# A change to a kernel

A Trainium2 kernel in Tile for eight cores. Each change is traced through the code before it is run; then its result is given, and at the end why.

## The inputs

From the reference program:

~~~python
kernel_name = 'mk_decoder_preln_d1_seqx_r8_4354c8'
~~~

The reference program's inputs, by name, type and shape, before any split over the cores:

~~~text
x: bfloat16 [4, 256, 256]
ctx_1024: bfloat16 [4, 256, 128]
L0_attn_w_atten: bfloat16 [768, 256]
L0_attn_w_proj: bfloat16 [256, 256]
L0_xattn_Wq: bfloat16 [128, 128]
L0_xattn_bq: bfloat16 [128]
L0_xattn_Wk: bfloat16 [128, 128]
L0_xattn_bk: bfloat16 [128]
L0_ffn_W_up: bfloat16 [1024, 256]
L0_ffn_W_gate: bfloat16 [1024, 256]
L0_ffn_W_down: bfloat16 [256, 1024]
~~~

## The kernel

This version passes the check below.

~~~python
import numpy as np
import ml_dtypes
import concourse.bass as bass
from concourse import mybir
from concourse.replica_groups import get_cc_xor_peer_info
BF = mybir.dt.bfloat16
F32 = mybir.dt.float32
I16 = mybir.dt.int16
A = mybir.AluOpType
ACT = mybir.ActivationFunctionType
X = mybir.AxisListType.X
ET = mybir.EngineType
NEG = -1.0e30
def input_shard_spec():
    b = ("core_a", "core_b")
    c = b + ("hbm",)
    return {
        "x": (b, None, None),
        "ctx_1024": (b, None, None),
        "L0_ffn_W_up": (c, None),
        "L0_ffn_W_gate": (c, None),
        "L0_ffn_W_down": (None, c),
    }
def _consts():
    p = np.arange(128)
    theta = 10000.0 ** (-(2.0 * (p % 8)) / 16.0)
    ang = theta[:, None] * np.arange(256)[None, :]
    rope = np.concatenate([np.cos(ang), np.sin(ang)], axis=1)
    mb = np.where(np.arange(129)[None, :] > 2 * (p % 64)[:, None] + 1, NEG, 0.0)
    pm = ((p // 8) % 4)[:, None] == np.arange(4)[None, :]
    b = ml_dtypes.bfloat16
    return mb.astype(b), rope.astype(b), pm.astype(np.float32)
def kernel(tc, ins, outs):
    nc = tc.nc
    out = outs[0]
    mb_np, rope_np, pm_np = _consts()
    mb_d = nc.inline_tensor(mb_np, name="k_mask")
    rope_d = nc.inline_tensor(rope_np, name="k_rope")
    pm_d = nc.inline_tensor(pm_np, name="k_parity")
    with (
        tc.sbuf_pool(name="sb", bufs=1) as sb,
        tc.psum_pool(name="psW", bufs=1) as psW,
        tc.psum_pool(name="psA", bufs=3) as psA,
        tc.psum_pool(name="psS", bufs=4) as psS,
        tc.manual_schedule(engines={ET.PE, ET.Activation, ET.DVE, ET.Pool, ET.SP}),
    ):
        def bank(name, shape, dt=F32):
            return psA.tile(shape, dt, name=name, tag="m")
        def sbank(name, shape, dt=F32):
            return psS.tile(shape, dt, name=name, tag="s")
        T = lambda name, shape, dt=BF: sb.tile(shape, dt, name=name)
        mm = nc.tensor.matmul
        trn = nc.tensor.transpose
        ts, tt, stt = nc.vector.tensor_scalar, nc.vector.tensor_tensor, nc.vector.scalar_tensor_tensor
        act = nc.scalar.activation
        vcopy, scopy, pcopy = nc.vector.tensor_copy, nc.scalar.copy, nc.gpsimd.tensor_copy
        x_sb = T("x_sb", [128, 2, 256])
        ctx = T("ctx", [128, 2, 128])
        wq = T("wq", [128, 128])
        wk = T("wk", [128, 128])
        wT = T("wT", [128, 2, 768])
        wpT = T("wpT", [128, 2, 256])
        rope_t = T("rope_t", [128, 512])
        bq = T("bq", [128, 1])
        pm = T("pm", [128, 4], F32)
        mb = T("mb", [128, 129])
        wp = T("wp", [128, 2, 256])
        ws = T("ws", [128, 3, 256])
        wsT = [T(f"wsT{m}", [128, 2, 128] if m < 2 else [128, 256]) for m in range(3)]
        ffn = [ins["L0_ffn_W_up"], ins["L0_ffn_W_gate"], ins["L0_ffn_W_down"]]
        nc.sync.dma_start(out=x_sb[:, 0, :], in_=ins["x"][0, 0:128, :])
        nc.scalar.dma_start(out=x_sb[:, 1, :], in_=ins["x"][0, 128:256, :])
        nc.scalar.preload_act_table_set("natural_log_exp_and_others")
        nc.scalar.dma_start(out=ctx[:], in_=ins["ctx_1024"][0].rearrange("(a p) d -> p a d", p=128))
        for m in range(2):
            nc.scalar.dma_start(out=ws[:, m, :], in_=ffn[m][:, :])
        nc.sync.dma_start_transpose(out=wT[:], in_=ins["L0_attn_w_atten"][:, :])
        for m in range(3):
            nc.sync.dma_start_transpose(out=wsT[m][:], in_=ffn[m][:, :])
        wsrc = T("wsrc", [128, 512])
        eps = T("eps", [128, 1], F32)
        nc.vector.memset(wsrc[:], 0.0)
        nc.vector.memset(eps[:], 1e-5)
        onec = T("onec", [128, 1])
        ones = T("ones", [128, 128], F32)
        part = T("part", [128, 4], F32)
        nc.vector.memset(part[:], 0.0)
        nc.vector.memset(onec[:], 1.0)
        nc.vector.memset(ones[:], 1.0)
        every = T("every", [128, 8, 256])
        nc.vector.memset(every[:, 1:8, :], 0.0)
        ident = T("ident", [128, 128])
        nc.gpsimd.memset(ident[:], 0.0)
        nc.gpsimd.affine_select(out=ident[:], in_=ident[:], compare_op=A.not_equal, fill=1.0, base=0, pattern=[[-1, 128]], channel_multiplier=1)
        nc.gpsimd.dma_start(out=ws[:, 2, :].rearrange("p (a e) -> p a e", a=2), in_=ffn[2].rearrange("(a p) e -> p a e", p=128))
        nc.gpsimd.dma_start(out=rope_t[:], in_=rope_d[:, :])
        nc.gpsimd.dma_start(out=wq[:], in_=ins["L0_xattn_Wq"][:, :])
        nc.gpsimd.dma_start(out=wk[:], in_=ins["L0_xattn_Wk"][:, :])
        nc.gpsimd.dma_start(out=bq[:], in_=ins["L0_xattn_bq"].rearrange("(p o) -> p o", o=1))
        nc.gpsimd.dma_start(out=pm[:], in_=pm_d[:, :])
        nc.gpsimd.dma_start(out=mb[:], in_=mb_d[:, :])
        nc.gpsimd.dma_start(out=wp[:], in_=ins["L0_attn_w_proj"].rearrange("(a p) d -> p a d", p=128))
        h_po = nc.gpsimd.snap(nc.gpsimd.partition_id() % 2)
        cosk, sink = rope_t[:, 0:256], rope_t[:, 256:512]
        vx = T("vx", [128, 2, 16, 17])
        XA = T("XA", [128, 2, 256])
        XI = T("XI", [128, 2, 256])
        RM = T("RM", [128, 2, 256])
        msk = T("msk", [128, 128])
        sel = T("sel", [128, 64])
        ropq = T("ropq", [128, 2, 128])
        pcopy(sel[:], ident[:, bass.ds(h_po, 64, 2)])
        for i in range(2):
            pcopy(ropq[:, i, :], rope_t[:, i * 256 : i * 256 + 256][:, bass.ds(h_po, 128, 2)])
        pcopy(msk[:], mb[:, bass.ds(1 - h_po, 128)])
        nc.gpsimd.memset(vx[:, :, :, 16:17], 1.0)
        nc.gpsimd.memset(XI[:], 0.0)
        for i in range(2):
            pcopy(XI[:, i, 128 * i : 128 * i + 128], ident[:])
        wb = [psW.tile([128, 512], F32, name="wb", tag="w")]
        def warm(n, w=512):
            for _ in range(n):
                mm(wb[0][:, 0:w], lhsT=wsrc[:, 0:128], rhs=wsrc[:, 0:w], start=True, stop=True)
        warm(3)
        h_pe = nc.tensor.snap(nc.tensor.partition_id() % 2)
        warm(5)
        st1 = T("st1", [128, 2, 6], F32)
        mv1 = T("mv1", [128, 2, 2], F32)
        rs1 = [T(f"rs1{i}", [128, 1], F32) for i in range(2)]
        xn = [T(f"xn{i}", [128, 256]) for i in range(2)]
        ctxT = T("ctxT", [128, 256], F32)
        g32 = T("g32", [128, 129], F32)
        t32 = T("t32", [128, 256], F32)
        xT = T("xT", [128, 2, 2, 128])
        for i in range(2):
            nc.vector.bn_stats(st1[:, i, :], x_sb[:, i, :])
            nc.vector.bn_aggr(mv1[:, i, :], st1[:, i, :])
            act(rs1[i][:], mv1[:, i, 1:2], ACT.Ln, bias=eps[:, 0:1])
            act(rs1[i][:], rs1[i][:], ACT.Exp, scale=-0.5)
        for i in range(2):
            ts(xn[i][:], x_sb[:, i, :], mv1[:, i, 0:1], rs1[i][:], op0=A.subtract, op1=A.mult)
        aw = T("aw", [128, 768])
        p_x = [bank(f"p_x{t}", [128, 2, 128], BF) for t in range(2)]
        p_ct = bank("p_ct", [128, 256], BF)
        def xtrans(t):
            for d in range(2):
                trn(p_x[t][:, d, :], xn[t][:, d * 128 : d * 128 + 128], ident[:])
        xtrans(0)
        scopy(xT[:, 0], p_x[0][:])
        xtrans(1)
        vcopy(xT[:, 1], p_x[1][:])
        for i in range(2):
            trn(p_ct[:, i * 128 : i * 128 + 128], ctx[:, i, :], ident[:])
        scopy(ctxT[:], p_ct[:])
        ts(aw[:].bitcast(I16), ws[:].rearrange("p a b -> p (a b)").bitcast(I16), 0x7FFF, None, op0=A.bitwise_and)
        qp = bank("p_q", [128, 2, 128])
        for e in range(2):
            for d in range(2):
                mm(qp[:, e, :].rearrange("p (t q) -> p t q", t=2), lhsT=wT[:, d, e:256:2], rhs=xT[:, :, d, bass.ds(h_pe, 64, 2)], start=(d == 0), stop=(d == 1))
        kp = bank("p_k", [128, 2, 256])
        for e in range(2):
            for d in range(2):
                mm(kp[:, e, :].rearrange("p (t q) -> p t q", t=2), lhsT=wT[:, d, 256 + e : 512 : 2], rhs=xT[:, :, d, :], start=(d == 0), stop=(d == 1))
        qs = T("qs", [128, 2, 128])
        ks = T("ks", [128, 2, 256])
        scopy(qs[:], qp[:])
        for e in range(2):
            scopy(ks[:, e, :], kp[:, e, :])
        asum = T("asum", [128, 3], F32)
        sums = T("sums", [128, 8, 4], F32)
        p_ab = sbank("p_ab", [128, 4])
        for m in range(3):
            for b in range(2):
                mm(p_ab[:, m : m + 1], lhsT=aw[:, m * 256 + b * 128 : m * 256 + b * 128 + 128], rhs=onec[:], start=(m == 0 and b == 0), stop=(m == 2 and b == 1), skip_group_check=True)
        vcopy(asum[:], p_ab[:, 0:3])
        vp = bank("p_v", [128, 2, 256])
        for t in range(2):
            for d in range(2):
                mm(vp[:, t, :], lhsT=xT[:, t, d, :], rhs=wT[:, d, 512:768], start=(d == 0), stop=(d == 1))
        p_tot = sbank("p_tot", [128, 4])
        mm(p_tot[:, 0:3], lhsT=ones[:], rhs=asum[:], start=True, stop=True)
        p_g = sbank("p_g", [128, 129])
        mm(p_g[:, 0:128], lhsT=wq[:], rhs=wk[:], start=True, stop=False, skip_group_check=True)
        mm(p_g[:, 128:129], lhsT=wk[:], rhs=bq[:], start=False, stop=True, skip_group_check=True)
        scopy(g32[:], p_g[:])
        qT = T("qT", [128, 2, 128])
        kT = T("kT", [128, 2, 256])
        qm = [T(f"qm{pr}", [128, 2, 2, 128]) for pr in range(2)]
        def rope(dst, src, c, s, n, nm):
            a, b = T("ra" + nm, [128, 2, n]), T("rb" + nm, [128, 2, n])
            tt(a[:], src[:], c.unsqueeze(1).to_broadcast([128, 2, n]), op=A.mult)
            tt(b[:], src[:], s.unsqueeze(1).to_broadcast([128, 2, n]), op=A.mult)
            if nm == "q":
                vcopy(part[:, 0:3], p_tot[:, 0:3])
            tt(dst[:, 0, :], a[:, 0, :], b[:, 1, :], op=A.subtract)
            tt(dst[:, 1, :], a[:, 1, :], b[:, 0, :], op=A.add)
        rope(qT, qs, ropq[:, 0, :], ropq[:, 1, :], 128, "q")
        with tc.collective(replica_groups=[list(range(8))], shared_outs=[sums[:]], sems=1) as cc:
            (recv,) = cc.sems
            cc.remote_dma_broadcast_einops(sums[:], part[:], remote_sem=recv, repeat="R p f -> S p R f")
            cc.wait_inc(recv, 16, acquire=[sums[:]])
        for a in range(2):
            act(qm[0][:, :, a, :], qT[:], ACT.Copy, scale=pm[:, a : a + 1])
        scopy(vx[:, :, :, 0:16], vp[:].rearrange("p t (h d) -> p t h d", d=16))
        p_wp = sbank("p_wp", [128, 2, 256], BF)
        for c in range(2):
            for n in range(2):
                trn(p_wp[:, c, n * 128 : n * 128 + 128], wp[:, n, c * 128 : c * 128 + 128], ident[:])
        scopy(wpT[:], p_wp[:])
        warm(1)
        p_t = bank("p_t", [128, 256])
        mm(p_t[:], lhsT=g32[:, 0:128], rhs=ctxT[:], start=True, stop=True)
        rope(kT, ks, cosk, sink, 256, "k")
        for a in range(2):
            ts(qm[1][:, :, a, :], qT[:], pm[:, 2 + a : 3 + a], None, op0=A.mult)
        ts(t32[:], p_t[:], g32[:, 128:129], None, op0=A.add)
        idr = ident[:, 0:64].unsqueeze(1).to_broadcast([128, 2, 64])
        a2 = lambda ap: ap.rearrange("p (a q) -> p a q", a=2)
        def s_mask(s):
            mm(a2(s[:, 0:256])[:, :, 0:64], lhsT=msk[:], rhs=idr, start=True, stop=False, skip_group_check=True)
            mm(a2(s[:, 256:384]), lhsT=msk[:], rhs=idr, start=False, stop=False, skip_group_check=True)
        def s_qk(pr, js, ss):
            for e in range(2):
                for j, s in zip(js, ss):
                    r = slice(32 * j, 32 * j + 32)
                    mm(a2(s[:, 0:256]), lhsT=kT[r, e, 0:128], rhs=qm[pr][r, e, :, :], start=False, stop=False, skip_group_check=True)
            for e in range(2):
                for j, s in zip(js, ss):
                    r = slice(32 * j, 32 * j + 32)
                    mm(a2(s[:, 256:384]), lhsT=kT[r, e, 128:256], rhs=qm[pr][r, e, :, 64:128], start=False, stop=(e == 1), skip_group_check=True)
        PT = [[T(f"PT{pr}{j}", [128, 384]) for j in range(4)] for pr in range(2)]
        def s_exp(pr, j, s):
            act(PT[pr][j][:], s[:], ACT.Exp, scale=0.25)
        S0 = [sbank("s", [128, 384]) for _ in range(4)]
        for s in S0:
            s_mask(s)
        warm(1)
        s_qk(0, range(4), S0)
        for j in range(4):
            s_exp(0, j, S0[j])
        en = bank("p_en", [128, 2, 256])
        for i in range(2):
            mm(en[:, i, :], lhsT=t32[:, i * 128 : i * 128 + 128], rhs=ctxT[:], start=True, stop=True)
        nmx = T("nmx", [128, 2], F32)
        ea = T("ea", [128, 2, 256])
        es = T("es", [128, 2], F32)
        er = T("er", [128, 2], F32)
        tot = T("tot", [128, 3], F32)
        scl = T("scl", [128, 3], F32)
        inv = T("inv", [128, 3], F32)
        sgd = T("sgd", [128, 1], F32)
        ti = T("ti", [128, 3, 256], I16)
        tw = [T("twug", [128, 512]), T("twd", [128, 256])]
        tug = T("tug", [128, 8, 2, 2, 128])
        td = T("td", [128, 8, 256])
        nc.vector.tensor_reduce(tot[:], sums[:, :, 0:3].rearrange("p r m -> p m r"), axis=X, op=A.add)
        ts(scl[:], tot[:], 1.0 / 262144.0, 1e-8, op0=A.mult, op1=A.add)
        nc.vector.reciprocal(inv[:], scl[:])
        def tern(m):
            src = wsT[m][:].rearrange("p c e -> p (c e)") if m < 2 else wsT[m][:]
            ts(ti[:, m, :], src, inv[:, m : m + 1], -1.0, op0=A.mult, op1=A.max)
        tern(0)
        tern(1)
        ts(tw[0][:], ti[:, 0:2, :].rearrange("p m f -> p (m f)"), 1.0, None, op0=A.min)
        nc.vector.tensor_reduce(nmx[:], en[:], axis=X, op=A.max, negate=True)
        tern(2)
        ts(tw[1][:], ti[:, 2, :], 1.0, None, op0=A.min)
        with tc.collective(replica_groups=[list(range(8))], shared_outs=[tug[:], td[:]], sems=2) as cc:
            cc.remote_dma_broadcast_einops(tug[:].rearrange("p r m c e -> p r (m c e)"), tw[0][:], remote_sem=cc.sems[0], repeat="R p f -> S p R f")
            cc.remote_dma_broadcast_einops(td[:], tw[1][:], remote_sem=cc.sems[1], repeat="R p f -> S p R f")
            cc.wait_inc(cc.sems[0], 16, acquire=[tug[:]])
            cc.wait_inc(cc.sems[1], 16, acquire=[td[:]])
        def s1(g):
            ss = [sbank("s", [128, 384]) for _ in range(2)]
            for s in ss:
                s_mask(s)
            s_qk(1, (2 * g, 2 * g + 1), ss)
            return ss
        yp = None
        def av(pr, j):
            for a in range(2):
                h = 4 * j + 2 * pr + a
                mm(yp[:, h, :], lhsT=PT[pr][j][:, a * 128 : a * 128 + 128], rhs=vx[:, 0, h, :], start=(pr == 0 and j == 0 and a == 0), stop=False, skip_group_check=True)
            for a in range(2):
                h = 4 * j + 2 * pr + a
                mm(yp[64:128, h, :], lhsT=PT[pr][j][:, 256 + a * 64 : 320 + a * 64], rhs=vx[:, 1, h, :], start=False, stop=(pr == 1 and j == 3 and a == 1), skip_group_check=True)
        wb[0] = psW.tile([128, 512], F32, name="wb3", tag="w")
        ss0 = s1(0)
        warm(1)
        for j in range(2):
            s_exp(1, j, ss0[j])
        p_xo = bank("p_xo", [128, 2, 128])
        for n in range(2):
            for t in range(2):
                mm(p_xo[:, n, t * 64 : t * 64 + 64], lhsT=x_sb[:, t, n * 128 : n * 128 + 128], rhs=sel[:], start=(n == 0 and t == 0), stop=(n == 1 and t == 1), skip_group_check=True)
        xoT = T("xoT", [128, 2, 128])
        vcopy(xoT[:], p_xo[:])
        yp = psW.tile([128, 16, 17], F32, name="p_y", tag="w")
        av(0, 0)
        av(0, 1)
        ss1 = s1(1)
        for i in range(2):
            act(ea[:, i, :], en[:, i, :], ACT.Exp, bias=nmx[:, i : i + 1], accum_out=es[:, i : i + 1])
        for j in range(2):
            s_exp(1, 2 + j, ss1[j])
        av(0, 2)
        av(0, 3)
        wb[0] = bank("wb2", [128, 512])
        warm(2)
        nc.vector.reciprocal(er[:], es[:])
        dg = T("dg", [128, 2, 128])
        for i in range(2):
            ts(dg[:, i, :], ident[:], er[:, i : i + 1], None, op0=A.mult)
        pat = bank("p_at", [128, 2, 256])
        for n in range(2):
            for m in range(2):
                mm(pat[:, n, m * 128 : m * 128 + 128], lhsT=ea[:, m, n * 128 : n * 128 + 128], rhs=dg[:, m, :], start=(n == 0 and m == 0), stop=(n == 1 and m == 1), skip_group_check=True)
        vcopy(XA[:], pat[:])
        accX = sbank("accX", [128, 256])
        accA = sbank("accA", [128, 256])
        av(1, 0)
        for n in range(2):
            mm(accX[:], lhsT=xoT[:, n, :], rhs=XI[:, n, :], start=(n == 0), stop=False, skip_group_check=True)
        av(1, 1)
        av(1, 2)
        p_m = bank("p_m", [128, 2, 256])
        for c in range(2):
            for n in range(2):
                mm(p_m[:, c, :], lhsT=wp[:, n, c * 128 : c * 128 + 128], rhs=XA[:, n, :], start=(n == 0), stop=(n == 1))
        scopy(RM[:], p_m[:])
        av(1, 3)
        yn = T("yn", [128, 256])
        yT = T("yT", [128, 2, 128])
        rl = T("rl", [128, 16], F32)
        def ynorm(c):
            hs = slice(c * 8, c * 8 + 8)
            nc.vector.reciprocal(rl[:, hs], yp[:, hs, 16])
            tt(yn[:, c * 128 : c * 128 + 128].rearrange("p (h d) -> p h d", d=16), yp[:, hs, 0:16], rl[:, hs].unsqueeze(2).to_broadcast([128, 8, 16]), op=A.mult)
        def ytrans(c):
            p = bank("p_yT", [128, 128], BF)
            trn(p[:], yn[:, c * 128 : c * 128 + 128], ident[:])
            vcopy(yT[:, c, :], p[:])
        def yproj(c):
            mm(accX[:], lhsT=yT[:, c, :], rhs=wpT[:, c, :], start=False, stop=(c == 1), skip_group_check=True)
        def yprojA(c):
            mm(accA[:], lhsT=yT[:, c, :], rhs=RM[:, c, :], start=False, stop=(c == 1), skip_group_check=True)
        ynorm(0)
        ytrans(0)
        for n in range(2):
            mm(accA[:], lhsT=xoT[:, n, :], rhs=XA[:, n, :], start=(n == 0), stop=False, skip_group_check=True)
        ynorm(1)
        yproj(0)
        ytrans(1)
        yprojA(0)
        yprojA(1)
        yproj(1)
        warm(1)
        def bn(src, nm):
            st = T("st" + nm, [128, 6], F32)
            mv = T("mv" + nm, [128, 2], F32)
            nc.vector.bn_stats(st[:], src)
            nc.vector.bn_aggr(mv[:], st[:])
            return mv
        def rstd(mv, nm):
            rs = T("rs" + nm, [128, 1], F32)
            act(rs[:], mv[:, 1:2], ACT.Ln, bias=eps[:, 0:1])
            act(rs[:], rs[:], ACT.Exp, scale=-0.5)
            return rs
        ok = T("ok", [128, 2, 16], F32)
        nok = T("nok", [128, 2], F32)
        okb = T("okb", [128, 16], F32)
        okj = T("okj", [128, 16], F32)
        oki = T("oki", [128, 1], mybir.dt.int32)
        nc.gpsimd.tensor_scalar(ok[:, 0, :], rl[:], 1e-30, None, op0=A.is_gt)
        nc.gpsimd.tensor_scalar(ok[:, 1, :], rl[:], 1e20, None, op0=A.is_lt)
        nc.gpsimd.tensor_tensor(okb[:], ok[:, 0, :], ok[:, 1, :], op=A.mult)
        p_ok = bank("p_ok", [128, 16])
        xAs = T("xAs", [128, 256], F32)
        jk = T("jk", [128, 256], F32)
        sv = T("sv", [128, 8], F32)
        c_ = lambda i: sv[:, i : i + 1]
        mv3 = T("mv3", [128, 2], F32)
        rs3 = T("rs3", [128, 1], F32)
        x2p = T("x2p", [128, 256], F32)
        x3 = T("x3", [128, 256])
        mv2 = bn(accX[:], "2")
        scopy(xAs[:], accA[:])
        mm(p_ok[:], lhsT=ones[:], rhs=okb[:], start=True, stop=True)
        rs2 = rstd(mv2, "2")
        mvA = bn(xAs[:], "A")
        act(okj[:], p_ok[:], ACT.Copy, accum_out=nok[:, 0:1])
        nc.gpsimd.tensor_scalar(c_(3), mv2[:, 1:2], 1e-5, None, op0=A.add)
        nc.gpsimd.tensor_tensor(c_(4), mvA[:, 1:2], rs2[:], op=A.mult)
        nc.gpsimd.tensor_scalar(c_(5), c_(4), 128.0, None, op0=A.mult)
        nc.gpsimd.tensor_copy(oki[:], nok[:, 0:1])
        stt(jk[:], xAs[:], mvA[:, 0:1], accX[:], op0=A.subtract, op1=A.mult, accum_out=c_(0))
        ts(c_(2), c_(0), c_(5), rs2[:, 0:1], op0=A.add, op1=A.mult)
        act(rs3[:], c_(2), ACT.Ln, scale=1.0 / 128.0, bias=c_(3))
        act(rs3[:], rs3[:], ACT.Exp, scale=-0.5)
        ts(mv3[:, 0:1], mvA[:, 0:1], rs2[:, 0:1], mv2[:, 0:1], op0=A.mult, op1=A.add)
        stt(x2p[:], xAs[:], rs2[:, 0:1], accX[:], op0=A.mult, op1=A.add)
        n_ok = nc.values_load(oki[0:1, 0:1], engines=(ET.PE, ET.Activation, ET.DVE), min_val=0, max_val=2048)
        tt(sgd[:], scl[:, 1:2], scl[:, 2:3], op=A.mult)
        ts(x3[:], x2p[:], mv3[:, 0:1], rs3[:, 0:1], op0=A.subtract, op1=A.mult)
        p3 = bank("p_x3", [128, 2, 128], BF)
        for d in range(2):
            trn(p3[:, d, :], x3[:, d * 128 : d * 128 + 128], ident[:])
        x3T = T("x3T", [128, 2, 128])
        vcopy(x3T[:], p3[:])
        m2 = T("m2", [128, 1], F32)
        x2 = T("x2", [128, 256], F32)
        nc.gpsimd.tensor_tensor(m2[:], mv2[:, 0:1], rs2[:], op=A.mult)
        nc.gpsimd.tensor_scalar(x2[:], x2p[:], m2[:, 0:1], None, op0=A.subtract)
        def redo():
            rmk = T("rmk", [128, 256])
            nc.vector.memset(rmk[0:64, 128:256], NEG)
            nc.vector.memset(rmk[64:128, 0:128], 0.0)
            vcopy(rmk[0:64, 0:128], msk[0:64, :])
            vcopy(rmk[64:128, 128:256], msk[64:128, :])
            y2 = psW.tile([128, 16, 17], F32, name="r_y", tag="w")
            sc = T("r_sc", [128, 256], F32)
            nm = T("r_nm", [128, 2], F32)
            P = T("r_P", [128, 256])
            Pt = T("r_Pt", [128, 2, 128])
            for h in range(16):
                j, pr, a = h // 4, h // 2 % 2, h % 2
                r = slice(32 * j, 32 * j + 32)
                s = sbank("r_s", [128, 256])
                mm(s[:], lhsT=ident[:], rhs=rmk[:], start=True, stop=False, skip_group_check=True)
                for e in range(2):
                    mm(s[:], lhsT=qm[pr][r, e, a, :], rhs=kT[r, e, :], start=False, stop=(e == 1), skip_group_check=True)
                scopy(sc[:], s[:])
                nc.vector.tensor_reduce(nm[:, 0:1], sc[:], axis=X, op=A.max, negate=True)
                ts(nm[:, 1:2], nm[:, 0:1], 0.25, None, op0=A.mult)
                act(P[:], sc[:], ACT.Exp, scale=0.25, bias=nm[:, 1:2])
                p = bank("r_p", [128, 2, 128], BF)
                for t in range(2):
                    trn(p[:, t, :], P[:, t * 128 : t * 128 + 128], ident[:])
                scopy(Pt[:], p[:])
                for t in range(2):
                    mm(y2[:, h, :], lhsT=Pt[:, t, :], rhs=vx[:, t, h, :], start=(h == 0 and t == 0), stop=(h == 15 and t == 1), skip_group_check=True)
            ys = T("r_ys", [128, 16, 17], F32)
            scopy(ys[:], y2[:])
            nc.vector.reciprocal(rl[:], ys[:, :, 16])
            tt(yn[:].rearrange("p (h d) -> p h d", d=16), ys[:, :, 0:16], rl[:].unsqueeze(2).to_broadcast([128, 16, 16]), op=A.mult)
            p = bank("r_p", [128, 2, 128], BF)
            for c in range(2):
                trn(p[:, c, :], yn[:, c * 128 : c * 128 + 128], ident[:])
            scopy(yT[:], p[:])
            x1s = T("r_x1", [128, 256], F32)
            for dst, w0, w1 in ((x1s, XI, wpT), (xAs, XA, RM)):
                acc = sbank("r_acc", [128, 256])
                for n in range(2):
                    mm(acc[:], lhsT=xoT[:, n, :], rhs=w0[:, n, :], start=(n == 0), stop=False, skip_group_check=True)
                for c in range(2):
                    mm(acc[:], lhsT=yT[:, c, :], rhs=w1[:, c, :], start=False, stop=(c == 1), skip_group_check=True)
                scopy(dst[:], acc[:])
            mvr = bn(x1s[:], "r2")
            rsr = rstd(mvr, "r2")
            stt(x2p[:], xAs[:], rsr[:, 0:1], x1s[:], op0=A.mult, op1=A.add)
            mr = T("r_m", [128, 1], F32)
            tt(mr[:], mvr[:, 0:1], rsr[:], op=A.mult)
            ts(x2[:], x2p[:], mr[:, 0:1], None, op0=A.subtract)
            mvq = bn(x2p[:], "r3")
            rsq = rstd(mvq, "r3")
            ts(x3[:], x2p[:], mvq[:, 0:1], rsq[:, 0:1], op0=A.subtract, op1=A.mult)
            p = bank("r_p", [128, 2, 128], BF)
            for d in range(2):
                trn(p[:, d, :], x3[:, d * 128 : d * 128 + 128], ident[:])
            scopy(x3T[:], p[:])
        with tc.If(n_ok != 2048, preferred_fallthrough_block=False, name="guard"):
            redo()
        hT = [T(f"hT{g}", [128, 2, 128]) for g in range(4)]
        sl_ = [T(f"silu{g}", [128, 2, 128]) for g in range(4)]
        po = psW.tile([128, 256], F32, name="p_o", tag="w")
        def down(g):
            for e in (2 * g, 2 * g + 1):
                mm(po[:], lhsT=hT[g][:, e % 2, :], rhs=td[:, e, :], start=(e == 0), stop=(e == 7))
        for g in range(4):
            u = [sbank("up", [128, 2, 128]), bank("gp", [128, 2, 128])]
            for k in range(2):
                for e in range(2):
                    for d in range(2):
                        mm(u[k][:, e, :], lhsT=tug[:, 2 * g + e, k, d, :], rhs=x3T[:, d, :], start=(d == 0), stop=(d == 1))
            act(sl_[g][:], u[0][:], ACT.Silu, scale=scl[:, 0:1])
            tt(hT[g][:], u[1][:], sl_[g][:], op=A.mult)
            if g > 1:
                down(g - 2)
        down(2)
        down(3)
        stt(every[:, 0, :], po[:], sgd[:, 0:1], x2[:], op0=A.mult, op1=A.add)
        with tc.collective(replica_groups=[list(range(8))], shared_outs=[every[:, 1:8, :]], sems=1) as cc:
            (recv,) = cc.sems
            for arm in tc.SwitchCoreId([ET.Pool], n=128):
                r = arm.logical % 8
                if r:
                    peer = get_cc_xor_peer_info(arm.logical, r, node_id_4=arm.node_id_4)
                    cc.remote_dma(every[:, r, :], every[:, 0, :], remote_sem=recv, pid=peer.peer_pid, routing_id=peer.peer_routing_id, dma_engine_mask=peer.peer_dma_mask)
                else:
                    cc.wait_entry_barrier(synchronizes=[every[:, 1:8, :]])
                    peers = [get_cc_xor_peer_info(arm.logical + k, k, node_id_4=arm.node_id_4) for k in range(1, 8)]
                    cc.wait_inc(recv, sum(p.peer_dma_mask.bit_count() for p in peers), acquire=[every[:, 1:8, :]])
        ev = every[:].rearrange("p (b h) d -> p b (h d)", h=2)
        ov = out[:, :, :].rearrange("b (p h) d -> p b (h d)", h=2)
        nc.sync.dma_start(out=ov[0:64], in_=ev[0:64])
        nc.scalar.dma_start(out=ov[64:128], in_=ev[64:128])
~~~

## The check

Each version is built for the chip and then run in the instruction-level simulator with its race detector on. The run must end, and the outputs must be finite and agree with the reference within bounds. A version can fail by a data race, a semaphore race, a deadlock, NaN or inf, wrong values, a read of memory that it has not written, or a refusal by the build. The simulator fills memory that was never written with NaN and refuses most reads of bytes that still belong to an earlier tile. Tile gives a tile its slot at its first write; tiles of one tag take their slots in the order in which the code first writes them, while other ready work may be reordered; a deadlock over slots is found when the kernel is built.

## Change 1, to the kernel above

~~~diff
--- before.py
+++ after.py
@@ -202,18 +202,13 @@
         for a in range(2):
             act(qm[0][:, :, a, :], qT[:], ACT.Copy, scale=pm[:, a : a + 1])
         scopy(vx[:, :, :, 0:16], vp[:].rearrange("p t (h d) -> p t h d", d=16))
-        p_wp = sbank("p_wp", [128, 2, 256], BF)
-        for c in range(2):
-            for n in range(2):
-                trn(p_wp[:, c, n * 128 : n * 128 + 128], wp[:, n, c * 128 : c * 128 + 128], ident[:])
-        scopy(wpT[:], p_wp[:])
         warm(1)
         p_t = bank("p_t", [128, 256])
         mm(p_t[:], lhsT=g32[:, 0:128], rhs=ctxT[:], start=True, stop=True)
         rope(kT, ks, cosk, sink, 256, "k")
         for a in range(2):
             ts(qm[1][:, :, a, :], qT[:], pm[:, 2 + a : 3 + a], None, op0=A.mult)
-        ts(t32[:], p_t[:], g32[:, 128:129], None, op0=A.add)
+        act(t32[:], p_t[:], ACT.Identity, bias=g32[:, 128:129])
         idr = ident[:, 0:64].unsqueeze(1).to_broadcast([128, 2, 64])
         a2 = lambda ap: ap.rearrange("p (a q) -> p a q", a=2)
         def s_mask(s):
@@ -239,8 +234,11 @@
         for j in range(4):
             s_exp(0, j, S0[j])
         en = bank("p_en", [128, 2, 256])
-        for i in range(2):
+        def escore(i):
             mm(en[:, i, :], lhsT=t32[:, i * 128 : i * 128 + 128], rhs=ctxT[:], start=True, stop=True)
+            nc.vector.tensor_reduce(nmx[:, i : i + 1], en[:, i, :], axis=X, op=A.max, negate=True)
+        def eexp(i):
+            act(ea[:, i, :], en[:, i, :], ACT.Exp, bias=nmx[:, i : i + 1], accum_out=es[:, i : i + 1])
         nmx = T("nmx", [128, 2], F32)
         ea = T("ea", [128, 2, 256])
         es = T("es", [128, 2], F32)
@@ -253,16 +251,24 @@
         tw = [T("twug", [128, 512]), T("twd", [128, 256])]
         tug = T("tug", [128, 8, 2, 2, 128])
         td = T("td", [128, 8, 256])
+        def tern(m):
+            src = wsT[m][:].rearrange("p c e -> p (c e)") if m < 2 else wsT[m][:]
+            ts(ti[:, m, :], src, inv[:, m : m + 1], -1.0, op0=A.mult, op1=A.max)
+        def s1(g):
+            ss = [sbank("s", [128, 384]) for _ in range(2)]
+            for s in ss:
+                s_mask(s)
+            s_qk(1, (2 * g, 2 * g + 1), ss)
+            return ss
+        escore(0)
+        ss0 = s1(0)
         nc.vector.tensor_reduce(tot[:], sums[:, :, 0:3].rearrange("p r m -> p m r"), axis=X, op=A.add)
         ts(scl[:], tot[:], 1.0 / 262144.0, 1e-8, op0=A.mult, op1=A.add)
         nc.vector.reciprocal(inv[:], scl[:])
-        def tern(m):
-            src = wsT[m][:].rearrange("p c e -> p (c e)") if m < 2 else wsT[m][:]
-            ts(ti[:, m, :], src, inv[:, m : m + 1], -1.0, op0=A.mult, op1=A.max)
         tern(0)
         tern(1)
         ts(tw[0][:], ti[:, 0:2, :].rearrange("p m f -> p (m f)"), 1.0, None, op0=A.min)
-        nc.vector.tensor_reduce(nmx[:], en[:], axis=X, op=A.max, negate=True)
+        escore(1)
         tern(2)
         ts(tw[1][:], ti[:, 2, :], 1.0, None, op0=A.min)
         with tc.collective(replica_groups=[list(range(8))], shared_outs=[tug[:], td[:]], sems=2) as cc:
@@ -270,12 +276,6 @@
             cc.remote_dma_broadcast_einops(td[:], tw[1][:], remote_sem=cc.sems[1], repeat="R p f -> S p R f")
             cc.wait_inc(cc.sems[0], 16, acquire=[tug[:]])
             cc.wait_inc(cc.sems[1], 16, acquire=[td[:]])
-        def s1(g):
-            ss = [sbank("s", [128, 384]) for _ in range(2)]
-            for s in ss:
-                s_mask(s)
-            s_qk(1, (2 * g, 2 * g + 1), ss)
-            return ss
         yp = None
         def av(pr, j):
             for a in range(2):
@@ -284,51 +284,39 @@
             for a in range(2):
                 h = 4 * j + 2 * pr + a
                 mm(yp[64:128, h, :], lhsT=PT[pr][j][:, 256 + a * 64 : 320 + a * 64], rhs=vx[:, 1, h, :], start=False, stop=(pr == 1 and j == 3 and a == 1), skip_group_check=True)
-        wb[0] = psW.tile([128, 512], F32, name="wb3", tag="w")
-        ss0 = s1(0)
-        warm(1)
-        for j in range(2):
-            s_exp(1, j, ss0[j])
         p_xo = bank("p_xo", [128, 2, 128])
         for n in range(2):
             for t in range(2):
                 mm(p_xo[:, n, t * 64 : t * 64 + 64], lhsT=x_sb[:, t, n * 128 : n * 128 + 128], rhs=sel[:], start=(n == 0 and t == 0), stop=(n == 1 and t == 1), skip_group_check=True)
         xoT = T("xoT", [128, 2, 128])
         vcopy(xoT[:], p_xo[:])
+        for j in range(2):
+            s_exp(1, j, ss0[j])
+        ss1 = s1(1)
+        for i in range(2):
+            eexp(i)
+        for j in range(2):
+            s_exp(1, 2 + j, ss1[j])
         yp = psW.tile([128, 16, 17], F32, name="p_y", tag="w")
         av(0, 0)
         av(0, 1)
-        ss1 = s1(1)
-        for i in range(2):
-            act(ea[:, i, :], en[:, i, :], ACT.Exp, bias=nmx[:, i : i + 1], accum_out=es[:, i : i + 1])
-        for j in range(2):
-            s_exp(1, 2 + j, ss1[j])
+        p_wp = bank("p_wp", [128, 2, 256], BF)
+        for c in range(2):
+            for n in range(2):
+                trn(p_wp[:, c, n * 128 : n * 128 + 128], wp[:, n, c * 128 : c * 128 + 128], ident[:])
+        vcopy(wpT[:], p_wp[:])
+        dg = T("dg", [128, 2, 128])
+        pat = bank("p_at", [128, 2, 256])
+        def attT(m):
+            nc.vector.reciprocal(er[:, m : m + 1], es[:, m : m + 1])
+            ts(dg[:, m, :], ident[:], er[:, m : m + 1], None, op0=A.mult)
+            for n in range(2):
+                mm(pat[:, m, n * 128 : n * 128 + 128], lhsT=ea[:, m, n * 128 : n * 128 + 128], rhs=dg[:, m, :], start=(m == 0 and n == 0), stop=(m == 1 and n == 1), skip_group_check=True)
+            vcopy(XA[:, :, m * 128 : m * 128 + 128], pat[:, m, :].rearrange("p (n q) -> p n q", n=2))
         av(0, 2)
         av(0, 3)
-        wb[0] = bank("wb2", [128, 512])
-        warm(2)
-        nc.vector.reciprocal(er[:], es[:])
-        dg = T("dg", [128, 2, 128])
-        for i in range(2):
-            ts(dg[:, i, :], ident[:], er[:, i : i + 1], None, op0=A.mult)
-        pat = bank("p_at", [128, 2, 256])
-        for n in range(2):
-            for m in range(2):
-                mm(pat[:, n, m * 128 : m * 128 + 128], lhsT=ea[:, m, n * 128 : n * 128 + 128], rhs=dg[:, m, :], start=(n == 0 and m == 0), stop=(n == 1 and m == 1), skip_group_check=True)
-        vcopy(XA[:], pat[:])
-        accX = sbank("accX", [128, 256])
-        accA = sbank("accA", [128, 256])
         av(1, 0)
-        for n in range(2):
-            mm(accX[:], lhsT=xoT[:, n, :], rhs=XI[:, n, :], start=(n == 0), stop=False, skip_group_check=True)
         av(1, 1)
-        av(1, 2)
-        p_m = bank("p_m", [128, 2, 256])
-        for c in range(2):
-            for n in range(2):
-                mm(p_m[:, c, :], lhsT=wp[:, n, c * 128 : c * 128 + 128], rhs=XA[:, n, :], start=(n == 0), stop=(n == 1))
-        scopy(RM[:], p_m[:])
-        av(1, 3)
         yn = T("yn", [128, 256])
         yT = T("yT", [128, 2, 128])
         rl = T("rl", [128, 16], F32)
@@ -344,16 +332,32 @@
             mm(accX[:], lhsT=yT[:, c, :], rhs=wpT[:, c, :], start=False, stop=(c == 1), skip_group_check=True)
         def yprojA(c):
             mm(accA[:], lhsT=yT[:, c, :], rhs=RM[:, c, :], start=False, stop=(c == 1), skip_group_check=True)
+        accX = sbank("accX", [128, 256])
+        for n in range(2):
+            mm(accX[:], lhsT=xoT[:, n, :], rhs=XI[:, n, :], start=(n == 0), stop=False, skip_group_check=True)
+        attT(0)
+        attT(1)
         ynorm(0)
         ytrans(0)
+        av(1, 2)
+        accA = sbank("accA", [128, 256])
         for n in range(2):
             mm(accA[:], lhsT=xoT[:, n, :], rhs=XA[:, n, :], start=(n == 0), stop=False, skip_group_check=True)
+        yproj(0)
+        av(1, 3)
+        p_m = bank("p_m", [128, 2, 256])
+        for c in range(2):
+            for n in range(2):
+                mm(p_m[:, c, :], lhsT=wp[:, n, c * 128 : c * 128 + 128], rhs=XA[:, n, :], start=(n == 0), stop=(n == 1))
+        for c in range(2):
+            scopy(RM[:, c, :], p_m[:, c, :])
         ynorm(1)
-        yproj(0)
+        wb[0] = sbank("wb2", [128, 512])
+        warm(1)
         ytrans(1)
         yprojA(0)
+        yproj(1)
         yprojA(1)
-        yproj(1)
         warm(1)
         def bn(src, nm):
             st = T("st" + nm, [128, 6], F32)
@@ -374,7 +378,7 @@
         nc.gpsimd.tensor_scalar(ok[:, 0, :], rl[:], 1e-30, None, op0=A.is_gt)
         nc.gpsimd.tensor_scalar(ok[:, 1, :], rl[:], 1e20, None, op0=A.is_lt)
         nc.gpsimd.tensor_tensor(okb[:], ok[:, 0, :], ok[:, 1, :], op=A.mult)
-        p_ok = bank("p_ok", [128, 16])
+        p_ok = sbank("p_ok", [128, 16])
         xAs = T("xAs", [128, 256], F32)
         jk = T("jk", [128, 256], F32)
         sv = T("sv", [128, 8], F32)
@@ -386,8 +390,13 @@
         mv2 = bn(accX[:], "2")
         scopy(xAs[:], accA[:])
         mm(p_ok[:], lhsT=ones[:], rhs=okb[:], start=True, stop=True)
+        def gate(m):
+            mm(wb[0][:, 0:2], lhsT=ones[:], rhs=m[:], start=True, stop=True)
         rs2 = rstd(mv2, "2")
+        warm(2)
         mvA = bn(xAs[:], "A")
+        gate(mvA)
+        warm(3)
         act(okj[:], p_ok[:], ACT.Copy, accum_out=nok[:, 0:1])
         nc.gpsimd.tensor_scalar(c_(3), mv2[:, 1:2], 1e-5, None, op0=A.add)
         nc.gpsimd.tensor_tensor(c_(4), mvA[:, 1:2], rs2[:], op=A.mult)
@@ -399,6 +408,8 @@
         act(rs3[:], rs3[:], ACT.Exp, scale=-0.5)
         ts(mv3[:, 0:1], mvA[:, 0:1], rs2[:, 0:1], mv2[:, 0:1], op0=A.mult, op1=A.add)
         stt(x2p[:], xAs[:], rs2[:, 0:1], accX[:], op0=A.mult, op1=A.add)
+        gate(mv3)
+        warm(3)
         n_ok = nc.values_load(oki[0:1, 0:1], engines=(ET.PE, ET.Activation, ET.DVE), min_val=0, max_val=2048)
         tt(sgd[:], scl[:, 1:2], scl[:, 2:3], op=A.mult)
         ts(x3[:], x2p[:], mv3[:, 0:1], rs3[:, 0:1], op0=A.subtract, op1=A.mult)
~~~

### Trace

1. The hunks in order.
 - Hunk 1 removes `p_wp` (tag `s`) with its copy to `wpT`, and moves the `t32` add from DVE to `ACT.Identity` with `bias=g32[:, 128:129]`.
 - Hunk 2 makes `escore(i)` (matmul into `en`, reduce into `nmx[:, i:i+1]`) and `eexp(i)`.
 - Hunk 3 moves `tern` and `s1` up; `escore(0)`, `ss0 = s1(0)` and `escore(1)` now surround the ternary steps.
 - Hunks 4 and 5 drop `wb3` (tag `w`), move `p_xo`, the exps and `ss1`, put `p_wp` in tag `m`, define `attT(m)` with `pat` indexed by m, and move `accX`/`accA`.
 - Hunk 6 interleaves `attT`, `ynorm`, `av(1,2)`, `av(1,3)` and `p_m`, copies `RM` by halves, and puts `wb2` in tag `s`.
 - Hunk 7 moves `p_ok` to tag `s`.
 - Hunks 8 and 9 add `gate(mvA)`, `gate(mv3)` and `warm` calls on `wb2`.

2. Tag `s`, 4 slots, by first write: `p_ab`, `p_tot`, `p_g`, four S0, two ss0, two ss1, `accX`, `accA`, `wb2`, `p_ok`. The first three are read by `vcopy(asum...)`, `vcopy(part...)` and `scopy(g32...)` before `s_mask` of S0. The four S0 are last read by `s_exp(0, j, S0[j])`, written before `s1(0)`. ss0 plus ss1 make four. ss1 is last read by `s_exp(1, 2 + j, ss1[j])`, before `accX`. At the end `accX`, `accA`, `wb2`, `p_ok` are four tiles in four slots. The next tile is `r_s` or `up`, after `stt(x2p[:]...)`, the `okj` activation and the last `warm(3)`. Does a first write wait on a later instruction? None does; this closes.

3. Tag `m`, 3 slots: ..., `p_t`, `en`, `p_xo`, `p_wp`, `pat`, `p_yT`, `p_m`, `p_yT`, `p_x3`. `en` lives until `eexp(1)`, which precedes `p_wp`, so at most `en` and `p_xo` overlap there. `pat` ends at the `vcopy(XA...)` in `attT(1)`, before `ytrans(0)`. There is room throughout.

4. Tag `w`, 1 slot: with `wb3` gone, the first `wb` is used last by the `warm(1)` after the S0 masks. Then `p_y` is first written in `av(0, 0)`. Does any `warm` between that and `wb[0] = sbank("wb2"...)` touch the old tile? The code between has none. `p_y` ends at `ynorm(1)`, before `r_y` or `p_o`.

5. `escore` reads closure names: `nmx` is assigned before `escore(0)`. `escore(0)` writes `en[:, 0, :]`, reduces it, then `escore(1)` uses start=True in the same bank. The Trainium skill's PSUM page says this clears bits and not data; nothing later accumulates on half 0, so `eexp(0)` reads intact values. The reduce of half 0 and the matmul of half 1 share a bank, but Tile orders accesses by bank.

6. `act(t32[:], p_t[:], ACT.Identity, bias=g32[:, 128:129])`: ACT may read PSUM, the bias is an fp32 per-partition SBUF column, and `scopy(g32[:], p_g[:])` wrote it earlier. The value is the same sum.

7. Cycles between engines: `ss0` needs `qm[1]` and `kT`, issued on DVE before the first reduce. DVE then waits for `sums`, whose sender is `part`, written inside `rope(qT...)`. `eexp(1)` needs `nmx[:, 1:2]`, after `tern(1)` on DVE; nothing in that DVE prefix needs `eexp`. `vcopy(xoT...)` comes after the collective in the code and needs only PE. No cycle is found.

8. `attT`: trip m=0 starts at n=0 and clears the bank, writes `pat[:, 0, 0:128]` and `pat[:, 0, 128:256]`, then copies to `XA[:, :, 0:128]`. Trip m=1 writes `pat[:, 1, :]` with clear bits, so it overwrites. Originally `pat[:, n, m*128...]` went to `XA[:, n, m*128...]`; the rearrange `p (n q) -> p n q` gives the same placement. Column m of `er` is computed per trip.

9. `ynorm(0)` reads heads 0 to 7 of `yp` before `av(1, 2)`. Head h = 4j + 2pr + a, so heads 0 to 7 need j = 0, 1 with both pr: `av(0,0)`, `av(0,1)`, `av(1,0)`, `av(1,1)`, all issued. `av(1,2)` writes heads 10 and 11, and `av(1,3)` heads 14 and 15, before `ynorm(1)`. The bits were cleared once by the very first matmul, so those heads overwrite and then add. The skill's PSUM page allows a synchronised read in the middle of a group.

10. `accX` gets XI terms, `yproj(0)`, `yproj(1)`; `accA` gets XA terms after both `attT`, then `yprojA(0)`, `yprojA(1)`. `wpT` is written by `vcopy(wpT[:], p_wp[:])` well before `yproj(0)`; `RM` halves are written before `yprojA(0)`. Sums agree with the original.

11. `gate(m)` is `mm(wb[0][:, 0:2], lhsT=ones[:], rhs=m[:], ...)`, so it reads both columns of m, fp32 with fp32. For `mvA`, `nc.vector.bn_aggr(mv[:], st[:])` writes both columns. For `mv3 = T("mv3", [128, 2], F32)`, which lines write it? Only `ts(mv3[:, 0:1], mvA[:, 0:1], rs2[:, 0:1], mv2[:, 0:1], ...)`. The later read uses `mv3[:, 0:1]` alone, and `redo` uses `mvr` and `mvq`. No line writes `mv3[:, 1:2]`, and `sb` gives each name its own single slot, so no earlier tile supplies those bytes under that name.

12. Thus `gate(mv3)` streams 128 rows of which column 1 was never written. This is unconditional, before `n_ok` and the guard, and independent of timing. The matmul result lands in `wb2[:, 1]`, which nothing reads, and the following `warm(3)` overwrites it with zeros. So outputs stay correct; the fault is the read itself, of NaN-filled bytes, which could also be reported as NaN on the way.

13. Remaining: `warm(2)` and `warm(3)` write `wb2` alone, from `wsrc`, set by a memset. `p_ok` is an fp32 matmul of `ones` and `okb` as before, in its own bank.

14. Slots, order, accumulation and operands close. The single certain fault is the read of `mv3[:, 1:2]` by `gate(mv3)`. The forecast is a failure by a read of memory never written, with NaN on the way as the second way it might be named.

Verdict before the run: it reads memory that it has not written, or goes out of bounds (chance of passing: 5 in 100).

### Result

The version read memory that it had not written, or went out of bounds.

~~~text
concourse.bass_interp.WorkerFailure: Worker process crashed during simulation: 1 (exit code 1), 2 (exit code 1), 3 (exit code 1), 7 (exit code 1), 8 (exit code 1)
Worker 1 raised RuntimeError: Attempt to read data for sbuf tensor mv3_497 (id: 92) accessed memory that's partially uninitialized
(The other workers' errors are in this exception's `raised`, and on stderr.)
~~~

## Trying a fix

Steps 11 and 12 of the trace already found this fault. The message's `mv3_497` is the tile `mv3`, 128 by 2, and "partially uninitialized" is its column 1, which `gate(mv3)` streams as `rhs=m[:]`. The repair limits the operand to the written column and keeps the gate's wait on `mv3`.

~~~diff
--- before.py
+++ after.py
@@ -392,5 +392,5 @@
         mm(p_ok[:], lhsT=ones[:], rhs=okb[:], start=True, stop=True)
         def gate(m):
-            mm(wb[0][:, 0:2], lhsT=ones[:], rhs=m[:], start=True, stop=True)
+            mm(wb[0][:, 0:1], lhsT=ones[:], rhs=m[:, 0:1], start=True, stop=True)
         rs2 = rstd(mv2, "2")
         warm(2)
~~~

Column 0 of `mvA` comes from `bn_aggr` and column 0 of `mv3` from the `ts` before the gate, so both gates read written bytes and still wait for their producers. The output is one fp32 column of `wb2`, which nothing reads. No tile or slot is added. What remains is a fault hidden behind the crash: the reordered accumulation, the slots of tags `s` and `m`, or a one-column fp32 matmul that the build might refuse, though `p_g[:, 128:129]` already has one column. Chance of passing: 85 in 100.

The patched version passed the check.

The run confirms that the unwritten column was the fault and that no second one lay behind it; the patched version was not run on a chip. The patch cures the fault: both gates read one written column and still wait for `mvA` and `mv3`. It gives up only the second column of `gate(mvA)`, which was sound. The moved blocks passed together, and no hunk was tested alone.

## Why change 1 failed

The rule comes from the message: a matmul whose `rhs` takes in unwritten bytes is refused, even where its result is discarded. Before the change the one read of `mv3`, in `ts(x3[:], ...)`, took `mv3[:, 0:1]`, the column that is written, so the empty column did no harm.

On a chip (not run) only the checker's objection remains: the stray column lands in `wb2` column 1, no line reads `wb2`, and by the skill's PSUM page a starting matmul overwrites, so `warm(3)` replaces it with the products of the zeroed `wsrc`.

The trace in hindsight. The forecast was right. Step 11 decided it by listing the writers of `mv3`, and step 12 correctly placed the read before `n_ok` on every path. Recounted: `av(1, 2)` writes heads 10 and 11, `av(1, 3)` heads 14 and 15, and the late `s` tiles are four in four slots, as steps 9 and 2 say. The result settles the doubt in step 12 over how the fault would be named: as an uninitialized read. The patched version keeps the early `ynorm(0)`, the split `attT` and the order in which the slots are first written, and its pass is in keeping with steps 2 to 10.

To carry over. When a change adds a read of a whole tile, compare every part of the tile that it reads with the parts that earlier lines write, even if the result is discarded.
